# A change to a kernel

A Trainium2 kernel in Tile for eight cores. Each change is traced through the code before it is run; then its result is given, and at the end why.

## The inputs

From the reference program:

~~~python
kernel_name = 'mk_adj_resnorm_d4_adj_r2_82d9f9'
~~~

The reference program's inputs, by name, type and shape, before any split over the cores:

~~~text
x: bfloat16 [4096, 64]
adj: bfloat16 [4096, 4096]
L0_gnn_weight: bfloat16 [64, 64]
L0_gnn_bias: bfloat16 [64]
L1_gnn_W1: bfloat16 [64, 64]
L1_gnn_wih1: bfloat16 [192, 64]
L1_gnn_whh1: bfloat16 [192, 64]
L1_gnn_bih1: bfloat16 [192]
L1_gnn_bhh1: bfloat16 [192]
L1_gnn_W2: bfloat16 [64, 64]
L1_gnn_wih2: bfloat16 [192, 64]
L1_gnn_whh2: bfloat16 [192, 64]
L1_gnn_bih2: bfloat16 [192]
L1_gnn_bhh2: bfloat16 [192]
L2_gnn_W: bfloat16 [64, 64]
L3_gnn_W: bfloat16 [64, 128]
~~~

## The kernel

This version passes the check below.

~~~python
import ml_dtypes
import numpy as np
import concourse.bass as bass
import concourse.tile as tile
from concourse import mybir
DT = mybir.dt
ALU = mybir.AluOpType
AF = mybir.ActivationFunctionType
AX = mybir.AxisListType
ET = mybir.EngineType
NB = 8
CUT = 100.0
EPS = 1e-5
def input_shard_spec():
    return {"adj": (("core_a", "core_b", "hbm"), None)}
def kernel(tc, ins, outs):
    nc = tc.nc
    bf, f32, i16 = DT.bfloat16, DT.float32, DT.int16
    x, adj = ins["x"], ins["adj"]
    out = outs[0]
    pe = nc.tensor
    eye = np.eye(128, dtype=np.float32)
    tri = np.zeros((128, 128), dtype=np.float32)
    for p in range(128):
        tri[p, :p] = -128.0
    own = 128.0 * CUT * eye
    cen = np.kron(np.eye(2), np.eye(64) - 1.0 / 64.0).astype(np.float32)
    sel = np.zeros((128, 640), dtype=np.float32)
    for row, slot in ((0, 0), (1, 1), (2, 3), (3, 0), (4, 1), (5, 4)):
        sel[row, 128 * slot : 128 * slot + 128] = 1.0
    consts_np = np.concatenate(
        [tri + own, -128.0 - tri - own, eye, cen, sel], axis=1
    ).astype(ml_dtypes.bfloat16)
    consts_d = nc.inline_tensor(consts_np, name="consts_np")
    with (
        tc.sbuf_pool(name="big", bufs=1) as big,
        tc.sbuf_pool(name="l0", bufs=6) as l0,
        tc.sbuf_pool(name="l0m", bufs=8) as l0m,
        tc.sbuf_pool(name="lw", bufs=2) as lw,
        tc.psum_pool(name="ps", bufs=1) as psp,
    ):
        banks = [psp.tile([128, 512], f32, name=f"bank{i}") for i in range(8)]
        consts = big.tile([128, 1152], bf, name="consts")
        triw = consts[:, 0:128]
        lowu = consts[:, 128:256]
        ident = consts[:, 256:384]
        cenw = consts[:, 384:512]
        selw = consts[:, 512:1152]
        onesw = big.tile([128, 128], bf, name="onesw")
        nc.vector.memset(onesw[:], -128.0)
        nc.scalar.preload_act_table(AF.Abs_reciprocal_sqrt)
        xall = big.tile([128, NB, 4, 64], bf, name="xall")
        adjT = [big.tile([128, 4, 512], bf, name=f"adjT{a}") for a in range(NB)]
        sync_order = tc.manual_schedule(engines={ET.SP})
        sync_order.__enter__()
        nc.scalar.dma_start(out=consts[:, 0:256], in_=consts_d[:, 0:256])
        def load_adj(a, lo=0, hi=4):
            nc.sync.dma_start_transpose(
                out=adjT[a][:, lo:hi, :], in_=adj[:, 512 * a + 128 * lo : 512 * a + 128 * hi]
            )
        load_adj(7, 2, 4)
        load_adj(7, 0, 2)
        for a in (6, 5, 4, 3):
            load_adj(a)
        def load_x(lo):
            nc.sync.dma_start(
                out=xall[:, lo : lo + 4],
                in_=x[512 * lo : 512 * lo + 2048, :].rearrange("(a t p) f -> p a t f", a=4, p=128),
            )
        xown = big.tile([128, 4, 64], bf, name="xown")
        pid = nc.scalar.partition_id()
        zt = big.tile([128, 512], bf, name="zt")
        nc.vector.memset(zt[:], 0.0)
        ones32 = big.tile([128, 32], bf, name="ones32")
        nc.vector.memset(ones32[:], 1.0)
        epst = big.tile([128, 1], f32, name="epst")
        nc.vector.memset(epst[:], EPS)
        mhalf = big.tile([128, 1], f32, name="mhalf")
        nc.vector.memset(mhalf[:], -0.5)
        gath = [[big.tile([128, NB, 64], bf, name=f"gath{k}{t}")[:] for t in range(4)] for k in range(4)]
        gout = big.tile([128, NB, 256], bf, name="gout")
        def bd_load(name, n, src):
            t = big.tile([128, n, 128], bf, name=name)
            nc.gpsimd.memset(t[:], 0.0)
            for h in range(2):
                s = slice(64 * h, 64 * h + 64)
                nc.sync.dma_start(out=t[s, :, s], in_=src)
            return t
        load_x(4)
        load_adj(2)
        load_adj(1)
        load_x(0)
        load_adj(0)
        nc.sync.dma_start(out=consts[:, 256:1152], in_=consts_d[:, 256:1152])
        one = lambda w: w[:, :].unsqueeze(1)
        gru_in = []
        w0 = bd_load("w0", 1, one(ins["L0_gnn_weight"]))
        b0 = big.tile([128, 1], f32, name="b0")
        b0r = big.tile([128, 1], bf, name="b0r")
        nc.sync.dma_start(
            out=b0r[:], in_=ins["L0_gnn_bias"][:].rearrange("(o f) -> o f", o=1).to_broadcast([2, 64])
        )
        for k in (1, 2):
            wd = bd_load(f"W{k}", 1, one(ins[f"L1_gnn_W{k}"]))
            wih = bd_load(f"wih{k}", 3, ins[f"L1_gnn_wih{k}"][:, :].rearrange("(g o) f -> o g f", g=3))
            whh = bd_load(f"whh{k}", 3, ins[f"L1_gnn_whh{k}"][:, :].rearrange("(g o) f -> o g f", g=3))
            bt = big.tile([128, 2, 64], bf, name=f"bt{k}")
            nc.gpsimd.memset(bt[:], 0.0)
            for i, nm in ((0, "bih"), (3, "bhh")):
                nc.sync.dma_start(
                    out=bt[i : i + 3, :, :],
                    in_=ins[f"L1_gnn_{nm}{k}"][:].rearrange("(g f) -> g f", g=3).unsqueeze(1).to_broadcast([3, 2, 64]),
                )
            gru_in.append((wd, wih, whh, bt))
        pick_s = big.tile([128, 132], f32, name="pick_s")
        nc.gpsimd.tensor_copy(pick_s[:, 0:4], ident[:, 0::32])
        nc.gpsimd.tensor_copy(pick_s[:, 4:], ident)
        w2 = bd_load("w2", 1, one(ins["L2_gnn_W"]))
        w3 = bd_load("w3", 2, ins["L3_gnn_W"][:, :].rearrange("o (s f) -> o s f", s=2))
        sync_order.__exit__(None, None, None)
        def bview(i, n):
            return banks[i][:].bitcast(bf)[:, 0:n]
        def mm(o, lhsT, rhs, start, stop):
            pe.matmul(o, lhsT=lhsT, rhs=rhs, start=start, stop=stop, skip_group_check=True)
        def mm2(o, lhsT, rhs, start, stop):
            for h in range(2):
                half_cols = slice(64 * h, 64 * h + 64)
                mm(o[half_cols, :], lhsT[:, half_cols], rhs, start, stop)
        def tile_of(name, n):
            return big.tile([128, n], bf, name=name)
        w0T, w0c, w2T, w2c, w3c = (tile_of(n, w) for n, w in (("w0T", 128), ("w0c", 128), ("w2T", 128), ("w2c", 128), ("w3c", 256)))
        def tposes(ps, srcs):
            for g, src in enumerate(srcs):
                pe.transpose(ps[:, 128 * g : 128 * g + 128], src, ident)
        gru = []
        for k in range(2):
            gru.append({n: tile_of(f"{n}{k}", w) for n, w in (("wihT", 384), ("wh", 384), ("WT", 128), ("wi", 384))})
            gru[k]["bt"] = gru_in[k][3]
        def g3(t):
            return [t[:, g, :] for g in range(3)]
        vl, M, S2, A1, W = {}, {}, {}, {}, {}
        agg0 = banks[5][:, 0:256]
        CH = (0, 1, 2, 3)
        def mask(k, p=None):
            a = NB - 1 - k
            if k not in M:
                M[k] = l0m.tile([128, 4, 512], bf, name="m")
                S2[k] = l0.tile([128, 2, 512], bf, name="s2")
                W[k] = l0.tile([128, 4, 512], i16, name="w")
            sl = slice(0, 4) if p is None else slice(2 * p, 2 * p + 2)
            nc.vector.tensor_scalar(M[k][:, sl, :], adjT[a][:, sl, :], 0.0, None, op0=ALU.not_equal)
        def sums(k, p=None):
            m = M[k]
            if p is None and k > 3:
                nc.vector.tensor_tensor(S2[k][:], m[:, 0::2, :], m[:, 1::2, :], op=ALU.add)
            else:
                for q in (1, 0):
                    if p is None or p == q:
                        nc.vector.tensor_tensor(S2[k][:, q, :], m[:, 2 * q, :], m[:, 2 * q + 1, :], op=ALU.add)
            if p != 0:
                A1[k] = S2[k][:, 1, :]
                if k:
                    t = l0.tile([128, 512], bf, name="a1")
                    nc.vector.tensor_tensor(t[:], vl[k][:], S2[k][:, 1, :], op=ALU.add)
                    A1[k] = t[:]
            if p != 1 and k < NB - 1:
                vl[k + 1] = l0.tile([128, 512], bf, name="vl")
                nc.vector.tensor_tensor(vl[k + 1][:], A1[k], S2[k][:, 0, :], op=ALU.add)
        def relu(k, t, ch):
            nc.scalar.activation(W[k][:, t, :], ch, AF.Relu)
        def first(k, p):
            ch, t = banks[CH[(2 * k + 1 - p) % 4]][:], 2 * p + 1
            v = (vl[k][:] if k else None) if p else A1[k]
            if v is not None:
                mm2(ch, onesw[:], v, True, False)
            mm2(ch, triw, M[k][:, t, :], v is None, True)
            relu(k, t, ch)
        def second(k, p):
            ch, t = banks[CH[(2 * k + 1 - p) % 4]][:], 2 * p
            mm2(ch, lowu, M[k][:, t + 1, :], False, False)
            mm2(ch, triw, M[k][:, t, :], False, True)
            relu(k, t, ch)
        def agg(k, ts=(3, 2, 1, 0)):
            a = NB - 1 - k
            for t in ts:
                for h in range(2):
                    mm(
                        agg0[64 * h : 64 * h + 64, :].rearrange("q (c n) -> q c n", c=2), xall[:, a, t, :],
                        W[k][:, t, :].bitcast(bf).rearrange("p (c h n) -> p h c n", c=2, h=2)[:, h],
                        k == 0 and t == 3, k == NB - 1 and t == 0,
                    )
        xoT = big.tile([128, 256], bf, name="xoT")
        def own_feat():
            nc.vector.tensor_copy(b0[:], b0r[:])
            xown2 = xown[:].rearrange("p (c h) f -> p c (h f)", c=2)
            for c in range(2):
                mm2(banks[6][:, 128 * c : 128 * c + 128], xown2[:, c, :], ident, True, True)
            mm2(banks[4][:, 0:128], w0[:, 0, :], ident, True, True)
            nc.vector.tensor_scalar(xoT[:], banks[6][:, 0:256], b0[:], None, op0=ALU.add)
            nc.vector.tensor_copy(w0T[:], banks[4][:, 0:128])
        DPS, SCR = 7, 5
        left = [(a, t) for a in reversed(range(NB)) for t in reversed(range(4))]
        def fill(n):
            for _ in range(min(n, len(left))):
                a, t = left.pop(0)
                for g in range(4):
                    pe.matmul(
                        banks[DPS][32 * g : 32 * g + 32, 0:128], lhsT=ones32[:],
                        rhs=adjT[a][:, t, 128 * g : 128 * g + 128], start=(a, t) == (NB - 1, 3), stop=not left,
                        skip_group_check=True, tile_position=(0, 32 * g),
                    )
        pe_pool = tc.manual_schedule(engines={ET.PE, ET.Pool})
        pe_pool.__enter__()
        with tc.manual_schedule(engines={ET.Activation, ET.DVE}):
            def warm(n):
                for _ in range(n):
                    mm(banks[6][:], zt[:, 0:128], zt[:], True, True)
            warm(6)
            mask(0, 1)
            sums(0, 1)
            mask(0, 0)
            sums(0, 0)
            first(0, 1)
            first(0, 0)
            second(0, 1)
            nc.scalar.dma_start(
                out=xown[:], in_=x[bass.ds(pid * 512, 512), :].rearrange("(t p) f -> p t f", t=4)
            )
            mask(1, 1)
            mask(1, 0)
            sums(1)
            fill(4)
            for k in range(1, NB):
                first(k, 1)
                second(k - 1, 0)
                if k == 1:
                    fill(4)
                if k + 1 < NB:
                    if k < 3:
                        mask(k + 1, 1)
                        mask(k + 1, 0)
                    else:
                        mask(k + 1)
                    sums(k + 1)
                first(k, 0)
                second(k, 1)
                if k == 4:
                    for q in range(3):
                        agg(q)
                elif k > 4:
                    agg(k - 2)
            own_feat()
            second(7, 0)
            agg(6)
            mm2(banks[4][:, 128:256], w0T[:], cenw, True, True)
            nc.scalar.copy(w0c[:], banks[4][:, 128:256])
            agg(7)
        PN, TF, GT, AG = (4, 6), (4, 6), (2, 3), (0, 1)
        cs = [slice(0, 128), slice(128, 256)]
        late_order = tc.manual_schedule(engines={ET.Activation, ET.DVE})
        late_order.__enter__()
        with tc.collective(
            replica_groups=[list(range(8))],
            shared_outs=[g for gg in gath for g in gg] + [gout[:]],
            sems=19,
        ) as cc:
            def idle(n):
                for _ in range(n):
                    mm2(banks[SCR][:], zt[:, 0:128], zt[:], True, True)
            def pn(c, h):
                return banks[PN[h]][:, 64 * c : 64 * c + 64]
            def pn_mm(c, lhsT, w, start, stop):
                for h in range(2):
                    mm2(pn(c, h), lhsT, w[:, 64 * h : 64 * h + 64], start, stop)
            def tf(c, i=0):
                return banks[TF[c]][:, 256 + 128 * i : 384 + 128 * i]
            def gt(c, i):
                return banks[GT[c]][:, 128 * i : 128 * i + 128]
            def ag(c):
                return banks[AG[c]][:, 0:128]
            def node(name):
                return big.tile([128, 2, 128], bf, name=name)
            def feat(name):
                return big.tile([128, 256], bf, name=name)
            def tmp(name, c, dt=bf):
                return lw.tile([128, 128], dt, name=f"{name}{c}")
            def half(o, h):
                return o[:, 64 * h : 64 * h + 64]
            def square(c, h, st):
                sq = lw.tile([128, 64], bf, name=f"sq{c}{h}")
                nc.scalar.activation(sq[:], pn(c, h), AF.Square, scale=0.125, accum_out=st[:, h : h + 1])
            def rsqrt(rs, st):
                nc.scalar.activation(rs, st, AF.Abs_reciprocal_sqrt, bias=epst[:])
            def send(k, t, payload):
                cc.remote_dma_broadcast_einops(
                    gath[k][t], payload, remote_sem=cc.sems[4 * k + t], repeat="R p f -> S p R f"
                )
            def norm_send(k, c, o):
                st, var, six, rs = (
                    lw.tile([128, n], f32, name=f"{nm}{c}") for nm, n in (("st", 1), ("var", 2), ("six", 6), ("rs", 2))
                )
                nc.vector.bn_stats(six[:], pn(c, 1))
                nc.vector.bn_aggr(var[:], six[:])
                square(c, 0, st)
                rsqrt(rs[:, 0:1], st[:])
                nc.vector.tensor_scalar(half(o, 0), pn(c, 0), rs[:, 0:1], None, op0=ALU.mult)
                send(k, 2 * c, half(o, 0))
                rsqrt(rs[:, 1:2], var[:, 1:2])
                nc.scalar.activation(half(o, 1), pn(c, 1), AF.Identity, scale=rs[:, 1:2])
                send(k, 2 * c + 1, half(o, 1))
            def recv(k, ts=range(4)):
                for t in ts:
                    cc.wait_inc(cc.sems[4 * k + t], 16, acquire=[gath[k][t]])
            def spmm(k, t, c, start=False, stop=False):
                for a in range(NB):
                    for h in range(2):
                        lo = 256 * c + (h if k == 3 else 128 * h)
                        nodes = slice(lo, 256 * c + 256, 2) if k == 3 else slice(lo, lo + 128)
                        mm(
                            ag(c)[64 * h : 64 * h + 64, :], gath[k][t][:, a, :], adjT[a][:, t, nodes],
                            start and a == 0, stop and a == NB - 1,
                        )
            def to_feat(c, pairs):
                for i, (src, dst) in enumerate(pairs):
                    mm2(tf(c, i), src[:, c, :], ident, True, True)
                    (nc.vector.tensor_copy if c else nc.scalar.copy)(dst[:, cs[c]], tf(c, i))
            scale0 = float(2.0 ** (127 - CUT))
            agg0s = [tmp("agg0s", c) for c in range(2)]
            nc.vector.tensor_scalar_mul(agg0s[0][:], agg0[:, cs[0]], scale0)
            nc.scalar.mul(agg0s[1][:], agg0[:, cs[1]], scale0)
            x1, x1T = node("x1"), feat("x1T")
            pn_mm(0, xoT[:, cs[0]], cenw, True, False)
            pn_mm(1, xoT[:, cs[1]], cenw, False, False)
            fill(5)
            for c in range(2):
                pn_mm(c, agg0s[c][:], w0c[:], False, True)
            for c in range(2):
                norm_send(0, c, x1[:, c, :])
            recv(0)
            nc.scalar.preload_act_table(AF.Sigmoid)
            def prep(k):
                wd, wih, whh, _ = gru_in[k]
                tposes(bview(SCR, 896), g3(whh) + [wd[:, 0, :]] + g3(wih))
            def prep_copies(k):
                g = gru[k]
                nc.vector.tensor_copy(g["WT"][:], bview(SCR, 512)[:, 384:512])
                nc.vector.tensor_copy(g["wihT"][:], bview(SCR, 896)[:, 512:896])
                nc.vector.tensor_copy(g["wh"][:], bview(SCR, 384))
            def prep_wi(k):
                mm2(banks[SCR][:, 0:384], gru[k]["WT"][:], gru[k]["wihT"][:], True, True)
                nc.scalar.copy(gru[k]["wi"][:], banks[SCR][:, 0:384])
            prep(0)
            prep_copies(0)
            def gn(c, i):
                return banks[AG[c]][:, 128 + 128 * i : 256 + 128 * i]
            def biases(k, c):
                bias = gru[k]["bt"][:].rearrange("o h f -> o (h f)")
                mm2(banks[GT[c]][:, 0:256], bias, selw[:, 0:256], True, False)
                mm2(banks[AG[c]][:, 0:384], bias, selw[:, 256:640], True, False)
            def gru_pre(k, c, hT):
                g = gru[k]
                for o, j in ((gt(c, 0), 0), (gt(c, 1), 1), (gn(c, 1), 2)):
                    mm2(o, g["wh"][:, 128 * j : 128 * j + 128], hT[:, cs[c]], False, j == 2)
            def gate_mm(k, c, j, ags):
                o = (gt(c, 0), gt(c, 1), gn(c, 0))[j]
                mm2(o, gru[k]["wi"][:, 128 * j : 128 * j + 128], ags[:], False, True)
            def gru_layer(k, hT, work):
                ags, r, z, omz, t1, t2, zx, n, t3 = (
                    [tmp(nm, c, dt) for c in range(2)]
                    for nm, dt in (
                        ("ags", bf), ("r", f32), ("z", bf), ("omz", bf), ("t1", f32), ("t2", f32), ("zx", bf),
                        ("n", bf), ("t3", bf),
                    )
                )
                def gates(c, between=None):
                    gate_mm(k, c, 0, ags[c])
                    if between:
                        between()
                    gate_mm(k, c, 1, ags[c])
                    gate_mm(k, c, 2, ags[c])
                    nc.scalar.activation(r[c][:], gt(c, 0), AF.Sigmoid)
                    nc.scalar.activation(z[c][:], gt(c, 1), AF.Sigmoid)
                    nc.scalar.activation(omz[c][:], gt(c, 1), AF.Sigmoid, scale=-1.0)
                def mul1(c):
                    nc.vector.tensor_tensor(t1[c][:], r[c][:], gn(c, 1), op=ALU.mult)
                def add2(c):
                    nc.vector.tensor_tensor(t2[c][:], t1[c][:], gn(c, 0), op=ALU.add)
                    nc.scalar.activation(n[c][:], t2[c][:], AF.Tanh)
                def mulz(c):
                    (nc.vector if c else nc.gpsimd).tensor_tensor(zx[c][:], z[c][:], hT[:, cs[c]], op=ALU.mult)
                def mul3(c):
                    nc.vector.tensor_tensor(t3[c][:], omz[c][:], n[c][:], op=ALU.mult)
                if k == 0:
                    spmm(k, 0, 0)
                spmm(k, 1, 0)
                work(0)
                spmm(k, 0, 1)
                work(1)
                gru_pre(k, 0, hT)
                spmm(k, 2, 0)
                gru_pre(k, 1, hT)
                work("b")
                spmm(k, 3, 0, stop=True)
                nc.vector.tensor_copy(ags[0][:], ag(0))
                spmm(k, 1, 1)
                gates(0)
                mulz(0)
                spmm(k, 2, 1)
                spmm(k, 3, 1, stop=True)
                mul1(0)
                add2(0)
                nc.vector.tensor_copy(ags[1][:], ag(1))
                work("c")
                mul3(0)
                if k == 0:
                    pn_mm(0, zx[0][:], ident, True, False)
                    gates(1, lambda: pn_mm(0, t3[0][:], ident, False, True))
                else:
                    gates(1)
                work("d")
                yield t3[0], zx[0], lambda: mul1(1), lambda: add2(1)
                mulz(1)
                work("e")
                mul3(1)
                if k == 0:
                    pn_mm(1, zx[1][:], ident, True, False)
                    pn_mm(1, t3[1][:], ident, False, True)
                yield t3[1], zx[1], None, None
            def work_a(i):
                if i in (0, 1):
                    to_feat(i, [(x1, x1T)])
                elif i == "b":
                    prep_wi(0)
                elif i == "c":
                    prep(1)
                elif i == "e":
                    fill(len(left))
                    for c in range(2):
                        biases(1, c)
                    recv(1, (0,))
                    spmm(1, 0, 0)
            for c in range(2):
                biases(0, c)
            fill(11)
            h1, h1T = node("h1"), feat("h1T")
            for c, (_, _, more1, more2) in enumerate(gru_layer(0, x1T, work_a)):
                for h in range(2):
                    nc.vector.tensor_scalar(half(h1[:, c, :], h), pn(c, h), 0.0, None, op0=ALU.max)
                    send(1, 2 * c + h, half(h1[:, c, :], h))
                if c == 0:
                    more1()
                    more2()
            recv(1, (1, 2, 3))
            prep_copies(1)
            degs = big.tile([128, 128], f32, name="degs")
            deg, dcl, dsq, dnode, rdn = (
                big.tile([128, 4], f32, name=n) for n in ("deg", "dcl", "dsq", "dnode", "rdn")
            )
            dnb, rdb = (big.tile([128, 4, 64], f32, name=n) for n in ("dnb", "rdb"))
            rdeg, dinv = (big.tile([128, 256], f32, name=n) for n in ("rdeg", "dinv"))
            nc.vector.tensor_copy(degs[:], banks[DPS][:, 0:128])
            def spread(bank, col, b):
                for c in range(2):
                    o = banks[bank][:, col + 128 * c : col + 128 * c + 128]
                    mm(o, b[:, 2 * c : 2 * c + 2, :].rearrange("p t f -> p (t f)"), pick_s[:, 4:], True, True)
            def work_b(i):
                if i in (0, 1):
                    to_feat(i, [(h1, h1T)])
                elif i == "b":
                    prep_wi(1)
                elif i == "c":
                    mm(banks[DPS][:, 0:4], degs[:], pick_s[:, 0:4], True, True)
                elif i == "e":
                    nc.vector.tensor_copy(rdb[:], rdn[:].unsqueeze(2).to_broadcast([128, 4, 64]))
                    for c in range(2):
                        for g in range(2):
                            for h in range(2):
                                lo = 256 + 128 * c + 64 * g
                                mm(
                                    banks[SCR][64 * h : 64 * h + 64, lo : lo + 64], rdb[:, 2 * c + g, :],
                                    pick_s[:, 4 + h :: 2], True, True,
                                )
                elif i == "d":
                    for c in range(2):
                        pn_mm(c, x1T[:, cs[c]], cenw, c == 0, False)
                    pe.transpose(bview(SCR, 128), w2[:, 0, :], ident)
            def idle2(n):
                for _ in range(n):
                    mm2(banks[GT[0]][:], zt[:, 0:128], zt[:], True, True)
            x2, y2 = node("x2"), node("y2")
            def tf2(c, j, n=1):
                return banks[GT[c]][:, 256 + 128 * j : 256 + 128 * (j + n)]
            def turn2(c, j):
                mm2(tf2(c, j), (y2, x2)[j][:, c, :], ident, True, True)
            def scale2(c, rs):
                for h in range(2):
                    t = 2 * c + h
                    nc.vector.scalar_tensor_tensor(
                        half(y2[:, c, :], h), pn(c, h), rs[:, h : h + 1],
                        dnode[:, t : t + 1].to_broadcast([128, 64]), op0=ALU.mult, op1=ALU.mult,
                    )
                    send(2, t, half(y2[:, c, :], h))
            def own2(c, rs):
                for h in range(2):
                    nc.vector.tensor_scalar(half(x2[:, c, :], h), pn(c, h), rs[:, h : h + 1], None, op0=ALU.mult)
            for c, (t3, zx, more1, more2) in enumerate(gru_layer(1, h1T, work_b)):
                hp, hr = tmp("hp", c), tmp("hr", c)
                if c:
                    nc.scalar.copy(dnb[:], dnode[:].unsqueeze(2).to_broadcast([128, 4, 64]))
                    nc.scalar.preload_act_table(AF.Abs_reciprocal_sqrt)
                    spread(DPS, 128, dnb)
                else:
                    nc.vector.tensor_scalar(dcl[:], banks[DPS][:, 0:4], 1.0, 1e-35, op0=ALU.add, op1=ALU.max)
                    nc.gpsimd.tensor_tensor(dsq[:], dcl[:], mhalf[:].to_broadcast([128, 4]), op=ALU.pow)
                nc.vector.tensor_tensor(hp[:], t3[:], zx[:], op=ALU.add)
                if c:
                    scale2(0, rs)
                else:
                    nc.vector.tensor_scalar(deg[:], banks[DPS][:, 0:4], 1.0, None, op0=ALU.add)
                nc.vector.tensor_scalar(hr[:], hp[:], 0.0, None, op0=ALU.max)
                pn_mm(c, hr[:], cenw, False, True)
                if c:
                    mm2(banks[SCR][:, 64:192], w2T[:], cenw, True, True)
                    turn2(0, 0)
                else:
                    nc.scalar.copy(w2T[:], bview(SCR, 128))
                    idle2(2)
                    for i in range(2):
                        mm2(banks[GT[1]][:, 128 * i : 128 * i + 128], w3[:, i, :], cenw, True, True)
                    idle2(1)
                    more1()
                    six, var = lw.tile([128, 2, 6], f32, name="six"), lw.tile([128, 2, 2], f32, name="var")
                    rs = lw.tile([128, 2], f32, name="rsp")
                    for h in range(2):
                        nc.vector.bn_stats(six[:, h, :], pn(0, h))
                    for h in range(2):
                        nc.vector.bn_aggr(var[:, h, :], six[:, h, :])
                    ve = lw.tile([128, 2], f32, name="ve")
                    nc.gpsimd.tensor_scalar(ve[:], var[:, :, 1], EPS, None, op0=ALU.add)
                    nc.gpsimd.tensor_tensor(rs[:], ve[:], mhalf[:].to_broadcast([128, 2]), op=ALU.pow)
                    more2()
                    nc.vector.scalar_tensor_tensor(dnode[:], deg[:], 0.0, dsq[:], op0=ALU.is_gt, op1=ALU.mult)
                    nc.vector.reciprocal(rdn[:], deg[:])
            rs0 = rs
            st, var, six, rs = (
                lw.tile([128, n], f32, name=nm) for nm, n in (("st2", 1), ("var2", 2), ("six2", 6), ("rs2", 2))
            )
            nc.vector.bn_stats(six[:], pn(1, 1))
            nc.vector.bn_aggr(var[:], six[:])
            square(1, 0, st)
            rsqrt(rs[:, 0:1], st[:])
            rsqrt(rs[:, 1:2], var[:, 1:2])
            scale2(1, rs)
            own2(0, rs0)
            own2(1, rs)
            nc.vector.tensor_copy(dinv[:], banks[DPS][:, 128:384])
            nc.scalar.copy(w2c[:], banks[SCR][:, 64:192])
            xyT = [big.tile([128, 2, 128], bf, name=f"xyT{c}") for c in range(2)]
            nc.scalar.copy(xyT[0][:, 0, :], tf2(0, 0))
            recv(2)
            def tail(k, scale, hook, post, late=lambda c: None):
                a = [tmp("ags", c) for c in range(2)]
                spmm(k, 0, 0, True)
                spmm(k, 1, 0)
                hook(0)
                spmm(k, 0, 1, True)
                hook(1)
                spmm(k, 2, 0)
                hook(2)
                spmm(k, 3, 0, stop=True)
                nc.vector.tensor_tensor(a[0][:], ag(0), scale[:, cs[0]], op=ALU.mult)
                spmm(k, 1, 1)
                hook(3)
                post(0, a[0])
                spmm(k, 2, 1)
                spmm(k, 3, 1, stop=True)
                nc.vector.tensor_tensor(a[1][:], ag(1), scale[:, cs[1]], op=ALU.mult)
                late(0)
                idle(1)
                post(1, a[1])
                late(1)
            def own_mm(c):
                mm2(ag(c), ident, xyT[c][:, 0, :], False, False)
                pn_mm(c, xyT[c][:, 1, :], cenw, c == 0, False)
            def pre2(i):
                if i == 1:
                    turn2(0, 1)
                    nc.scalar.copy(xyT[0][:, 1, :], tf2(0, 1))
                elif i == 2:
                    turn2(1, 0)
                    turn2(1, 1)
                    nc.vector.tensor_copy(xyT[1][:].rearrange("p i n -> p (i n)"), tf2(1, 0, 2))
                    nc.scalar.copy(rdeg[:], banks[SCR][:, 256:512])
                    own_mm(0)
                elif i == 3:
                    own_mm(1)
            x3, x3T = node("x3"), feat("x3T")
            def post2(c, a):
                pn_mm(c, a[:], w2c[:], False, True)
                norm_send(3, c, x3[:, c, :])
            tail(2, dinv, pre2, post2)
            recv(3)
            idle(2)
            def rows4(c, feats, w, start, stop):
                for i in range(2):
                    mm(banks[PN[i]][64 * c : 64 * c + 64, 0:128], feats[:, i::2], w, start, stop)
            def pre3(i):
                if i < 2:
                    for g in range(2):
                        for h in range(2):
                            mm(
                                tf(i)[64 * h : 64 * h + 64, 64 * g : 64 * g + 64], half(x3[:, i, :], g),
                                ident[:, h::2], True, True,
                            )
                    (nc.vector.tensor_copy if i else nc.scalar.copy)(x3T[:, cs[i]], tf(i))
                elif i == 2:
                    for c in range(2):
                        rows4(c, x3T[:, cs[c]], w3c[:, 0:128], True, False)
            x4 = big.tile([128, 256], bf, name="x4")
            st4 = big.tile([128, 4, 2], f32, name="st4")
            six4 = big.tile([128, 2, 6], f32, name="six4")
            rs4 = big.tile([128, 4], f32, name="rs4")
            sq4 = big.tile([128, 64], bf, name="sq4")
            def post3(c, a):
                rows4(c, a[:], w3c[:, 128:256], False, True)
                q = slice(64 * c, 64 * c + 64)
                lo, hi = (banks[PN[i]][q, 0:128] for i in range(2))
                for h in range(2):
                    nc.scalar.activation(
                        sq4[q, :], half(lo, h), AF.Square, scale=0.125, accum_out=st4[q, h, 1:2]
                    )
                    nc.vector.bn_stats(six4[q, h, :], half(hi, h))
                for h in range(2):
                    nc.vector.bn_aggr(st4[q, 2 + h, :], six4[q, h, :])
                nc.scalar.activation(rs4[q, :], st4[q, :, 1], AF.Abs_reciprocal_sqrt, bias=epst[q, :])
                for h in range(2):
                    nc.scalar.activation(half(x4[q, 0:128], h), half(lo, h), AF.Identity, scale=rs4[q, h : h + 1])
            def send3(c):
                q = slice(64 * c, 64 * c + 64)
                nc.vector.tensor_tensor(
                    x4[q, 128:256].rearrange("p (h f) -> p h f", h=2),
                    banks[PN[1]][q, 0:128].rearrange("p (h f) -> p h f", h=2),
                    rs4[q, 2:4].unsqueeze(2).to_broadcast([64, 2, 64]), op=ALU.mult,
                )
                for t in range(1 + c):
                    b = out_part(c, t)
                    cc.remote_dma_broadcast_einops(
                        gout[b, :, :], x4[b, :], remote_sem=cc.sems[16 + c + t], repeat="R p f -> S p R f"
                    )
            def out_part(c, t):
                return slice(64 + 32 * t, 96 + 32 * t) if c else slice(0, 64)
            nc.vector.tensor_tensor(w3c[:, 0:128], banks[GT[1]][:, 0:128], cenw, op=ALU.add)
            nc.vector.tensor_copy(w3c[:, 128:256], banks[GT[1]][:, 128:256])
            tail(3, rdeg, pre3, post3, send3)
            outv = out[:, :].rearrange("(a p t) f -> p a (t f)", a=NB, p=128)
            for c, t in ((0, 0), (1, 0), (1, 1)):
                b = out_part(c, t)
                cc.wait_inc(cc.sems[16 + c + t], 16, acquire=[gout[b, :, :]])
                (nc.sync if c else nc.scalar).dma_start(out=outv[b], in_=gout[b, :, :])
        late_order.__exit__(None, None, None)
        pe_pool.__exit__(None, None, None)
~~~

## The check

Each version is built for the chip and then run in the instruction-level simulator with its race detector on. The run must end, and the outputs must be finite and agree with the reference within bounds. A version can fail by a data race, a semaphore race, a deadlock, NaN or inf, wrong values, a read of memory that it has not written, or a refusal by the build. The simulator fills memory that was never written with NaN and refuses most reads of bytes that still belong to an earlier tile. Tile gives a tile its slot at its first write; tiles of one tag take their slots in the order in which the code first writes them, while other ready work may be reordered; a deadlock over slots is found when the kernel is built.

## Change 1, to the kernel above

~~~diff
--- before.py
+++ after.py
@@ -601,9 +601,11 @@
             tail(2, dinv, pre2, post2)
             recv(3)
             idle(2)
+            def rows(c, i):
+                return banks[(PN, GT)[c][i]][64 * c : 64 * c + 64, 0:128]
             def rows4(c, feats, w, start, stop):
                 for i in range(2):
-                    mm(banks[PN[i]][64 * c : 64 * c + 64, 0:128], feats[:, i::2], w, start, stop)
+                    mm(rows(c, i), feats[:, i::2], w, start, stop)
             def pre3(i):
                 if i < 2:
                     for g in range(2):
@@ -618,20 +620,21 @@
                         rows4(c, x3T[:, cs[c]], w3c[:, 0:128], True, False)
             x4 = big.tile([128, 256], bf, name="x4")
             st4 = big.tile([128, 4, 2], f32, name="st4")
-            six4 = big.tile([128, 2, 6], f32, name="six4")
+            sv4 = big.tile([128, 64], bf, name="sv4")
             rs4 = big.tile([128, 4], f32, name="rs4")
             sq4 = big.tile([128, 64], bf, name="sq4")
             def post3(c, a):
                 rows4(c, a[:], w3c[:, 128:256], False, True)
                 q = slice(64 * c, 64 * c + 64)
-                lo, hi = (banks[PN[i]][q, 0:128] for i in range(2))
+                lo, hi = rows(c, 0), rows(c, 1)
                 for h in range(2):
                     nc.scalar.activation(
                         sq4[q, :], half(lo, h), AF.Square, scale=0.125, accum_out=st4[q, h, 1:2]
                     )
-                    nc.vector.bn_stats(six4[q, h, :], half(hi, h))
-                for h in range(2):
-                    nc.vector.bn_aggr(st4[q, 2 + h, :], six4[q, h, :])
+                    nc.vector.scalar_tensor_tensor(
+                        sv4[q, :], half(hi, h), 1.0 / 64.0, half(hi, h), op0=ALU.mult, op1=ALU.mult,
+                        accum_out=st4[q, 2 + h, 1:2],
+                    )
                 nc.scalar.activation(rs4[q, :], st4[q, :, 1], AF.Abs_reciprocal_sqrt, bias=epst[q, :])
                 for h in range(2):
                     nc.scalar.activation(half(x4[q, 0:128], h), half(lo, h), AF.Identity, scale=rs4[q, h : h + 1])
@@ -639,7 +642,7 @@
                 q = slice(64 * c, 64 * c + 64)
                 nc.vector.tensor_tensor(
                     x4[q, 128:256].rearrange("p (h f) -> p h f", h=2),
-                    banks[PN[1]][q, 0:128].rearrange("p (h f) -> p h f", h=2),
+                    rows(c, 1).rearrange("p (h f) -> p h f", h=2),
                     rs4[q, 2:4].unsqueeze(2).to_broadcast([64, 2, 64]), op=ALU.mult,
                 )
                 for t in range(1 + c):
~~~

### Trace

1. Hunks in order.
 - A new helper `rows(c, i)` returns `banks[(PN, GT)[c][i]][64 * c : 64 * c + 64, 0:128]`, and `rows4` writes through it. With `PN = (4, 6)` and `GT = (2, 3)`, c = 0 uses banks 4 and 6, and c = 1 uses banks 2 and 3.
 - `six4` (48 bytes a partition) goes and `sv4` (128 bytes) comes, both in pool `big`.
 - In `post3`, `lo, hi` come from `rows`. The `bn_stats` and `bn_aggr` pairs become one `scalar_tensor_tensor` per half, with `accum_out=st4[q, 2 + h, 1:2]`.
 - `send3` reads `rows(c, 1)`.
 - No semaphore or pool tag of a rotating pool is touched.

2. Regions of `rows`, by hand.
 - rows(0,0) is bank 4, partitions 0-63. rows(0,1) is bank 6, partitions 0-63.
 - rows(1,0) is bank 2, partitions 64-127. rows(1,1) is bank 3, partitions 64-127.
 - `feats[:, i::2]` has 64 columns out of 128, so the matmul writes 64 partitions and 128 columns. The shape matches the region, and the column start of 64 was already that of c = 1.
 - The closure names `PN` and `GT` are bound before the collective block, so they resolve.

3. Does c = 1 overwrite something live in bank 3?
 - Bank 3 columns 0:256 hold the product from `mm2(banks[GT[1]][:, 128 * i : 128 * i + 128], w3[:, i, :], cenw, True, True)`.
 - Its readers are `nc.vector.tensor_tensor(w3c[:, 0:128], banks[GT[1]][:, 0:128], cenw, op=ALU.add)` and the following `tensor_copy`. Both are written before `tail(3, ...)`.
 - The first rows4 write is in `pre3(2)`, inside that tail. It takes `w3c[:, 0:128]` as moving operand, so it already depends on the first reader. The write after the second read, of columns 128:256 in the same bank, is ordered by the bank tracker.
 - The weights survive in `w3c`, and the PSUM copy is dead.

4. Is anything live in bank 2, or in columns 256:512 of bank 3?
 - `tf2(c, j)` sits there. It is read by `nc.scalar.copy(xyT[0][:, 0, :], tf2(0, 0))`, the copy of `tf2(0, 1)`, and the vector copy of `tf2(1, 0, 2)`. All are in or before `pre2`, hence before tail 3.
 - The GRU gates in columns 0:256 of these banks are last read in `gru_layer(1, ...)`. Nothing is lost.

5. Do the accumulation bits hold from the start matmul to the stop matmul?
 - In `pre3(2)`, `rows4(c, x3T[:, cs[c]], w3c[:, 0:128], True, False)` issues for c = 0: bank 4 then bank 6, quadrants 0-1, start True. For c = 1 it issues bank 2 then bank 3, quadrants 2-3, start True.
 - PE then runs `spmm(3, 3, 0)` and `spmm(1, 1)` into the banks of `AG = (0, 1)`, post3(0) into 4 and 6, more spmm, and `idle(1)` into bank 5. The last is `rows4(1, a, ..., False, True)` into banks 2 and 3.
 - No start=True reaches banks 2 or 3 in that interval. The `tf(i)` writes of pre3(0) and pre3(1) lie in banks 4 and 6, columns 256 up, before the rows start. The second matmul adds to the first.

6. Is there a PSUM collision between engines?
 - ScalarE reads `lo` in bank 4 or 2, VectorE reads `hi` in bank 6 or 3, and PE writes c = 1 rows in banks 2 and 3 while c = 0 is evacuated from 4 and 6. The banks are separate, and same-bank pairs get an ordering from Tile.
 - `rs4[q, 2:4]` is read by `send3` after the activation that writes `rs4[q, :]`. This is a plain read after write.

7. Does the arithmetic of the new variance agree?
 - `w3c` comes from products with `cenw`, so each 64-wide group has mean zero. The variance is then the sum of x*x / 64.
 - ScalarE's version uses scale 0.125, and 0.125 squared is 1/64, the same factor as `1.0 / 64.0`.
 - The consumer is `st4[q, :, 1]`. Slots 0 and 1 come from Square, and slots 2 and 3 from the new accumulators. Slot component 0 is now never written for index 2 and 3, but the stride picks only component 1, so there is no unwritten read.
 - The intended mathematics is sound, if both tensor operands deliver their data.

8. Operand legality of the new instruction: `nc.vector.scalar_tensor_tensor(sv4[q, :], half(hi, h), 1.0 / 64.0, half(hi, h), op0=ALU.mult, op1=ALU.mult, accum_out=...)`.
 - Its in0 is `half(hi, h)` with `hi = rows(c, 1)`. For c = 0, h = 0 that is bank 6, partitions 0-63, columns 0:64, which is PSUM.
 - Its in1 is the same access pattern, also PSUM.
 - The Trainium skill's PSUM page (PSUM — Partial Sum Buffer) allows a VectorE instruction at most one tensor input from PSUM. Given two, the chip reads the second as zeros and raises no error. Only pointer scalars and two match pairs are exempt, and this op is neither. The scalar here is an immediate, so both tensor slots are really PSUM tensors.

9. Does the same situation exist elsewhere, to tell whether this is ordinary?
 - `mul1` pairs `r` (SBUF) with `gn(c, 1)`. `add2` pairs `t1` (SBUF) with `gn(c, 0)`. `scale2` pairs `pn(c, h)` with `dnode` in SBUF. The `tail` multiply pairs `ag(0)` with `scale` in SBUF. `send3` pairs a bank with `rs4`.
 - Every one has a single PSUM tensor. The new op is the only instruction with two, and it is emitted four times: c = 0, 1 by h = 0, 1.

10. What follows if nothing refuses it?
 - in1 = 0 makes every product 0, so the accumulator is 0. `rs4[q, 2:4]` becomes 1/sqrt(1e-5), about 316, in place of about 1/sigma. `x4[q, 128:256]` would then be scaled by a wrong factor, finite but far off.
 - A simulator that does not model the zeroing would give correct values. Which layer checks the rule is not in the printed lines. The Trainium skill states the silicon's behaviour and does not say what the builder does.

11. Space: `big` grows by 80 bytes before padding, on a total well below the usable size. Output `sv4` is bf16 in SBUF at `q`, and the accumulator output is f32 in SBUF. Neither raises a question.

12. Weighing. The bank moves, accumulation groups and `send3` read all close. The one fault is the double PSUM tensor input in `post3`, present on every schedule. A build-time operand check would meet it first, before any numbers exist. Wrong values in the `hi` half are the second possibility, and a pass remains only if the rule is neither checked nor modelled. The forecast is a refusal by the build over this operand pair.

Verdict before the run: the build refuses it (chance of passing: 14 in 100).

### Result

The version was refused by the build.

~~~text
AssertionError: scalar_tensor_tensor: in0 and in1 cannot both be in PSUM; an instruction reads at most one non-scalar input from PSUM (copy one to SBUF first)
~~~

## Trying a fix

Steps 8 and 9 found this fault. The message's in0 and in1 are the two `half(hi, h)` operands of `scalar_tensor_tensor` in `post3`, both views of `rows(c, 1)` in PSUM. The repair tried here puts one in SBUF; one float32 copy of `hi` per c serves both halves.

~~~diff
--- before.py
+++ after.py
@@ -622,4 +622,5 @@
             st4 = big.tile([128, 4, 2], f32, name="st4")
             sv4 = big.tile([128, 64], bf, name="sv4")
+            hs4 = big.tile([128, 128], f32, name="hs4")
             rs4 = big.tile([128, 4], f32, name="rs4")
             sq4 = big.tile([128, 64], bf, name="sq4")
@@ -628,4 +629,5 @@
                 q = slice(64 * c, 64 * c + 64)
                 lo, hi = rows(c, 0), rows(c, 1)
+                nc.vector.tensor_copy(hs4[q, :], hi)
                 for h in range(2):
                     nc.scalar.activation(
@@ -633,5 +635,5 @@
                     )
                     nc.vector.scalar_tensor_tensor(
-                        sv4[q, :], half(hi, h), 1.0 / 64.0, half(hi, h), op0=ALU.mult, op1=ALU.mult,
+                        sv4[q, :], half(hi, h), 1.0 / 64.0, half(hs4[q, :], h), op0=ALU.mult, op1=ALU.mult,
                         accum_out=st4[q, 2 + h, 1:2],
                     )
~~~

Each product now has one PSUM input and one SBUF input, both starting at partition 0 or 64. The copy precedes its reads on VectorE and keeps float32 values, so the sum of squares over 64 is unchanged. `hs4` adds 512 bytes a partition, which should fit. The bank moves traced clean. The remaining risk is a second refusal, likely over `accum_out`, which the first message may have hidden. Chance of passing: 85 in 100.

The patched version passed the check.

The run confirms that the build accepts the pairing of `half(hi, h)` with `half(hs4[q, :], h)`, and that the bank moves and the new sum of squares together agree with the reference; the patched version was not run on a chip. The patch cures the fault. It gives up only the copy-free form of the change: one more VectorE instruction per c and 512 bytes a partition. The second refusal feared in the forecast did not come. No other place needs mending.

## Why change 1 failed

The limit of one non-scalar PSUM input per instruction is checked while the kernel is built, so the first call, at c = 0, h = 0, is rejected before a program exists. The Trainium skill's page on PSUM gives the same limit for VectorE. It counts tensor inputs, so passing one access pattern twice does not help. Before the change, `bn_stats` took one PSUM input and `bn_aggr` read only `six4` in SBUF.

On a chip. The build refuses this version, so no program exists and nothing reaches a chip.

The trace in hindsight. The cause was reached correctly. Steps 8 and 9 decided it and hold, and so do the byte counts of step 1 and the growth of 80 bytes in step 11.

Step 12 guessed that a build-time check exists, which step 10 had left open; the message settles that doubt. The refusal left the readings on accumulation groups, bank reuse and the variance arithmetic not run. The patched version keeps those lines, and its pass agrees with steps 3 to 7 without testing each one alone. No second fault showed.

To carry over. When a change adds a VectorE instruction with two tensor inputs, other than the two match pairs that the PSUM page exempts, trace both to their pools: at most one may lie in PSUM, and the same PSUM slice passed twice counts as two. Pointer scalars do not count.
